# Router logits computed in transposed form (experts on partitions), evacuated by ScalarE and transposed back per token tile

A Trainium2 kernel in raw Bass, reviewed for correctness before it was run.

## The reference

~~~python
import numpy as np
import jax
import jax.numpy as jnp
def _softmax(x, axis=-1):
    return jax.nn.softmax(x, axis=axis)
def _gelu(x):
    return jax.nn.gelu(x, approximate=True)
def _silu(x):
    return jax.nn.silu(x)
def _sigmoid(x):
    return jax.nn.sigmoid(x)
def _layernorm(x, axis=-1, eps=1e-05):
    m = jnp.mean(x, axis=axis, keepdims=True)
    v = jnp.var(x, axis=axis, keepdims=True)
    return (x - m) / jnp.sqrt(v + eps)
def _scatter_add(tgt, idx, src, axis=0):
    return tgt.at[idx].add(src)
def _segment_sum(src, seg, n):
    return jax.ops.segment_sum(src, seg, n)
kernel_name = 'mk_gps_d1_gnn_r8_33d41a'
def setup_inputs(seed: int=0):
    np.random.seed(seed)
    _w = jnp.asarray
    def _rec_inputs():
        import jax
        import jax.numpy as jnp
        _gk = jax.random.key(seed)
        x = -0.0003713 + 1 * jax.random.normal(jax.random.fold_in(_gk, 1), (6250, 256), jnp.float32)
        src = jax.random.randint(jax.random.fold_in(_gk, 2), (100000,), 0, 6250, jnp.int32)
        dst = jax.random.randint(jax.random.fold_in(_gk, 3), (100000,), 0, 6250, jnp.int32)
        _o = jnp.argsort(dst, stable=True)
        src = src[_o]
        dst = dst[_o]
        return (x, src, dst)
    x, src, dst = _rec_inputs()
    def _L0_gnn_setup():
        import jax, jax.numpy as jnp
        import numpy as np
        N = 6250
        E = 100000
        DIN = 256
        DOUT = 256
        key = jax.random.key(seed)
        k1, k2, k3, k4 = jax.random.split(key, 4)
        x = jax.random.normal(k1, (N, DIN), dtype=jnp.float32)
        src = jax.random.randint(k2, (E,), 0, N, dtype=jnp.int32)
        dst = jax.random.randint(k3, (E,), 0, N, dtype=jnp.int32)
        edge_index = jnp.stack([src, dst])
        gain = 1.414
        limit = gain * np.sqrt(6.0 / (DIN + DOUT))
        W = jax.random.uniform(k4, (DIN, DOUT), dtype=jnp.float32, minval=-limit, maxval=limit)
        return {'x': x, 'W': W, 'edge_index': edge_index}
    _L0_gnn_all = _L0_gnn_setup()
    _L0_gnn_in = {k: v for k, v in _L0_gnn_all.items() if k in ('W',)}
    del _L0_gnn_all
    def _L0_mix_setup():
        import jax, jax.numpy as jnp
        import numpy as np
        D_MODEL = 256
        NUM_HEADS = 8
        DEPTH = D_MODEL // NUM_HEADS
        B, L = (32, 512)
        def _feature_map(x):
            return jax.nn.elu(x) + 1.0
        key = jax.random.key(seed)
        ks = jax.random.split(key, 9)
        sc = 1.0 / np.sqrt(D_MODEL)
        return {'x': jax.random.normal(ks[0], (B, L, D_MODEL), dtype=jnp.float32), 'wq': jax.random.normal(ks[1], (D_MODEL, D_MODEL), dtype=jnp.float32) * sc, 'bq': jnp.zeros((D_MODEL,), dtype=jnp.float32), 'wk': jax.random.normal(ks[2], (D_MODEL, D_MODEL), dtype=jnp.float32) * sc, 'bk': jnp.zeros((D_MODEL,), dtype=jnp.float32), 'wv': jax.random.normal(ks[3], (D_MODEL, D_MODEL), dtype=jnp.float32) * sc, 'bv': jnp.zeros((D_MODEL,), dtype=jnp.float32), 'wo': jax.random.normal(ks[4], (D_MODEL, D_MODEL), dtype=jnp.float32) * sc, 'bo': jnp.zeros((D_MODEL,), dtype=jnp.float32)}
    _L0_mix_all = _L0_mix_setup()
    _L0_mix_in = {k: v for k, v in _L0_mix_all.items() if k in ('wq', 'bq', 'wk', 'bk', 'wv', 'bv', 'wo', 'bo')}
    del _L0_mix_all
    def _L0_ffn_setup():
        import jax, jax.numpy as jnp
        import numpy as np
        TOP_K = 2
        LN_EPS = 1e-05
        key = jax.random.key(seed)
        ks = jax.random.split(key, 8)
        B, S, D, E, H = (16, 1024, 256, 8, 1024)
        x = jax.random.normal(ks[0], (B, S, D), dtype=jnp.float32)
        Wr = jax.random.normal(ks[1], (D, E), dtype=jnp.float32) * 0.1
        br = jnp.zeros((E,), dtype=jnp.float32)
        ln_g = jnp.ones((E, D), dtype=jnp.float32)
        ln_b = jnp.zeros((E, D), dtype=jnp.float32)
        W1 = jax.random.normal(ks[2], (E, D, H), dtype=jnp.float32) * (1.0 / np.sqrt(D))
        b1 = jnp.zeros((E, H), dtype=jnp.float32)
        W2 = jax.random.normal(ks[3], (E, H, D), dtype=jnp.float32) * (1.0 / np.sqrt(H))
        b2 = jnp.zeros((E, D), dtype=jnp.float32)
        return {'x': x, 'Wr': Wr, 'br': br, 'ln_g': ln_g, 'ln_b': ln_b, 'W1': W1, 'b1': b1, 'W2': W2, 'b2': b2}
    _L0_ffn_all = _L0_ffn_setup()
    _L0_ffn_in = {k: v for k, v in _L0_ffn_all.items() if k in ('Wr', 'br', 'ln_g', 'ln_b', 'W1', 'b1', 'W2', 'b2')}
    del _L0_ffn_all
    return {'x': x, 'src': src, 'dst': dst, 'L0_gnn_W': _L0_gnn_in['W'], 'L0_mix_wq': _L0_mix_in['wq'], 'L0_mix_bq': _L0_mix_in['bq'], 'L0_mix_wk': _L0_mix_in['wk'], 'L0_mix_bk': _L0_mix_in['bk'], 'L0_mix_wv': _L0_mix_in['wv'], 'L0_mix_bv': _L0_mix_in['bv'], 'L0_mix_wo': _L0_mix_in['wo'], 'L0_mix_bo': _L0_mix_in['bo'], 'L0_ffn_Wr': _L0_ffn_in['Wr'], 'L0_ffn_br': _L0_ffn_in['br'], 'L0_ffn_ln_g': _L0_ffn_in['ln_g'], 'L0_ffn_ln_b': _L0_ffn_in['ln_b'], 'L0_ffn_W1': _L0_ffn_in['W1'], 'L0_ffn_b1': _L0_ffn_in['b1'], 'L0_ffn_W2': _L0_ffn_in['W2'], 'L0_ffn_b2': _L0_ffn_in['b2']}
def reference(x, src, dst, L0_gnn_W, L0_mix_wq, L0_mix_bq, L0_mix_wk, L0_mix_bk, L0_mix_wv, L0_mix_bv, L0_mix_wo, L0_mix_bo, L0_ffn_Wr, L0_ffn_br, L0_ffn_ln_g, L0_ffn_ln_b, L0_ffn_W1, L0_ffn_b1, L0_ffn_W2, L0_ffn_b2):
    import jax
    import jax.numpy as jnp
    def _L0_gnn_ref(x, W, edge_index):
        import jax, jax.numpy as jnp
        import numpy as np
        N = 6250
        E = 100000
        DIN = 256
        DOUT = 256
        h = x @ W
        n = h.shape[0]
        src, dst = (edge_index[0], edge_index[1])
        mask = (src != dst).astype(h.dtype)
        loops = jnp.arange(n, dtype=src.dtype)
        fsrc = jnp.concatenate([src, loops])
        fdst = jnp.concatenate([dst, loops])
        w_cnt = jnp.concatenate([mask, jnp.ones(n, h.dtype)])
        deg = jax.ops.segment_sum(w_cnt, fdst, num_segments=n)
        dinv = jnp.where(deg > 0, jax.lax.rsqrt(deg), 0.0)
        edge_weight = dinv[fsrc] * dinv[fdst] * w_cnt
        out = jax.ops.segment_sum(edge_weight[:, None] * h[fdst], fsrc, num_segments=n)
        return out
    def _L0_mix_ref(x, wq, bq, wk, bk, wv, bv, wo, bo):
        import jax, jax.numpy as jnp
        import numpy as np
        D_MODEL = 256
        NUM_HEADS = 8
        DEPTH = D_MODEL // NUM_HEADS
        B, L = (32, 512)
        def _feature_map(x):
            return jax.nn.elu(x) + 1.0
        b, l, _ = x.shape
        q = (x @ wq + bq).reshape(b, l, NUM_HEADS, DEPTH)
        k = (x @ wk + bk).reshape(b, l, NUM_HEADS, DEPTH)
        v = (x @ wv + bv).reshape(b, l, NUM_HEADS, DEPTH)
        q = _feature_map(q)
        k = _feature_map(k)
        kv = jnp.einsum('blhd,blhe->bhde', k, v)
        k_sum = jnp.sum(k, axis=1)
        qkv = jnp.einsum('blhd,bhde->blhe', q, kv)
        normalizer = jnp.einsum('blhd,bhd->blh', q, k_sum) + 1e-06
        out = qkv / normalizer[..., None]
        out = out.reshape(b, l, D_MODEL)
        return out @ wo + bo
    def _L0_ffn_ref(x, Wr, br, ln_g, ln_b, W1, b1, W2, b2):
        import jax, jax.numpy as jnp
        import numpy as np
        TOP_K = 2
        LN_EPS = 1e-05
        B, S, D = x.shape
        N = B * S
        xt = x.reshape(N, D)
        logits = xt @ Wr + br
        probs = jax.nn.softmax(logits, axis=-1)
        top_p, top_idx = jax.lax.top_k(probs, TOP_K)
        weights = top_p / top_p.sum(axis=-1, keepdims=True)
        mu = xt.mean(axis=-1, keepdims=True)
        var = ((xt - mu) ** 2).mean(axis=-1, keepdims=True)
        xn = (xt - mu) * jax.lax.rsqrt(var + LN_EPS)
        xe = xn[None, :, :] * ln_g[:, None, :] + ln_b[:, None, :]
        h = jax.nn.gelu(jnp.einsum('end,edh->enh', xe, W1) + b1[:, None, :], approximate=False)
        y = jnp.einsum('enh,ehd->end', h, W2) + b2[:, None, :]
        y_tok = jnp.transpose(y, (1, 0, 2))
        sel = jnp.take_along_axis(y_tok, top_idx[:, :, None], axis=1)
        out = (weights[:, :, None] * sel).sum(axis=1)
        return out.reshape(B, S, D)
    edge_index = jnp.stack([src, dst])
    xn = _layernorm(x, axis=-1)
    x = x + _L0_gnn_ref(xn, L0_gnn_W, edge_index) + _L0_mix_ref(xn[None], L0_mix_wq, L0_mix_bq, L0_mix_wk, L0_mix_bk, L0_mix_wv, L0_mix_bv, L0_mix_wo, L0_mix_bo)[0]
    x = x + _L0_ffn_ref(_layernorm(x, axis=-1)[None], L0_ffn_Wr, L0_ffn_br, L0_ffn_ln_g, L0_ffn_ln_b, L0_ffn_W1, L0_ffn_b1, L0_ffn_W2, L0_ffn_b2)[0]
    return x
_drawn_inputs = setup_inputs
def setup_inputs(seed=0):
    import zlib
    import numpy as np
    out = dict(_drawn_inputs(seed))
    spreads = {'L0_mix_bq': (0.0, 0.8),
     'L0_mix_bk': (0.0, 0.8),
     'L0_mix_bv': (0.0, 0.1),
     'L0_mix_bo': (0.0, 0.1),
     'L0_ffn_br': (0.0, 0.1),
     'L0_ffn_ln_g': (1.0, 0.2),
     'L0_ffn_ln_b': (0.0, 0.1),
     'L0_ffn_b1': (0.0, 0.1),
     'L0_ffn_b2': (0.0, 0.1)}
    factors = {'L0_mix_wq': 3.548}
    for name, (base, spread) in spreads.items():
        noise = np.random.default_rng([zlib.crc32(name.encode()), seed]).standard_normal(out[name].shape)
        drawn = base * np.exp(spread * noise) if base else spread * noise
        out[name] = jnp.asarray(drawn.astype(out[name].dtype))
    for name, factor in factors.items():
        out[name] = (out[name] * factor).astype(out[name].dtype)
    return out
~~~

## The kernel before

This version passed the check below.

Parts that the change does not touch are left out, as marked.

~~~python
import concourse.bass as bass
from concourse import mybir
from contextlib import ExitStack
F32, BF16, I32, I16 = mybir.dt.float32, mybir.dt.bfloat16, mybir.dt.int32, mybir.dt.int16
ALU = mybir.AluOpType
ACT = mybir.ActivationFunctionType
AX = mybir.AxisListType
P = 128
N_NODES = 6250
D = 256
KD = D // P
NT = -(-N_NODES // P)
LAST = N_NODES - (NT - 1) * P
N_EDGES = 100000
DEPTH = 32
LN_EPS = 1e-5
EC = 784
FULL = N_EDGES // P
REST = N_EDGES - FULL * P
TPARTS, TPART = 7, NT // 7
HB = EC // NT
GT = 2
GN = GT * P
NGR = -(-NT // GT)
NBK = NGR + 1
ROW = 4
SORTN = 864
GSTEPS = 9
NG = SORTN // (8 * GSTEPS)
GV = 8 * GSTEPS
GR = GV // ROW
RPC = P // ROW
CODE = 13
MASK = (1 << 2 * CODE) - 1
FLAG = 0x40000000
PAD = NGR * GN
UNROLL = 4
BATCHES = 4
NROWS = SORTN // ROW
ROWS_MAX = (N_EDGES + (ROW - 1) * NGR * P) // ROW
CHUNKS_MAX = (ROWS_MAX + (RPC - 1) * NGR) // RPC
STEPS = -(-CHUNKS_MAX // (BATCHES * UNROLL))
CHUNKS = STEPS * BATCHES * UNROLL
CG = 8
CPAD = CG * P
E = 8
TOPK = 2
H = 1024
KH = H // P
ST = (N_NODES * TOPK - E) // P + E
SLOTS = ST * P
LGROUPS = [range(a, b) for a, b in zip((0, 6, 16, 32), (6, 16, 32, NT))]
NPAIR = (NT + 1) // 2
PICKS = TOPK * NT
PC = 14
assert EC % NT == 0 and SORTN % (8 * GSTEPS) == 0 and NT % 4 == 1 and ST % 2 == 1
CT_DVE = 14
HG = 4
# ... lines 59 to 89 left out
def gps_layer(nc, x, src, dst, src_rest, dst_rest, gnn_w, wq, bq, wkv, bkv, wo, bo,
              wr, br, ln_gT, ln_bT, w1, b1, w2, b2, out):
    ctx = ExitStack()
    with ctx:
        def sb(name, words, dt=F32):
            return ctx.enter_context(nc.sbuf_tensor(name, [P, words], dt))
        def sem(name):
            return ctx.enter_context(nc.semaphore(name))
        def dram(name, shape, dt):
            return nc.dram_tensor(name, shape, dt, kind="Internal").ap()
# ... lines 100 to 108 left out
        ACC = sb("ACC", (NT + 1) * D)
        CONST = sb("CONST", 4 * P)
        SMALL = sb("SMALL", 27 * 50)
        BIG = sb("BIG", 5650)
# ... lines 113 to 117 left out
        def grid(area, at, a, b, dt=F32):
            return piece(area, at, a * b, dt).rearrange("p (a b) -> p a b", b=b)
        ident, iota, tri, ones = (CONST[:, k * P:(k + 1) * P] for k in range(4))
        acc = grid(ACC, 0, NT + 1, D)
        def small(k, n=NT, dt=F32):
# ... lines 123 to 157 left out
        workI = piece(BIG, 4098, SORTN, I32)
        sorted_g, sorted_i = piece(BIG, 4962, GV), piece(BIG, 4962, GV, I32)
        stage_raw = [piece(BIG, 5034 + GV * s, GV, I32) for s in range(2)]
        row_at = [piece(BIG, 5178 + GR * s, GR, I32) for s in range(2)]
        row_all = piece(BIG, 5214, NROWS, I32)
        NF = SORTN - EC
        fill, fill_flat, fillI = grid(BIG, 5430, NGR, ROW - 1), piece(BIG, 5430, NF), piece(BIG, 5510, NF, I32)
        chunk_g = BIG[0:CG, 5440:5440 + P]
        chunk_w = BIG[0:CG, 5568:5568 + P // UNROLL]
        chunk_wI = BIG[0:CG, 5600:5600 + P // UNROLL].bitcast(I32)
        head_mask, wo_s = piece(W1A, S1, P), grid(W1A, S1 + P, KD, D)
        NH = P // DEPTH
        kv_ext = grid(W1A, S1 + 640, KD, P + NH)
        ksum = piece(W1A, S1 + 1152, KD)
        q_neg, q_exp, q_relu = (piece(W1A, S1 + 1200 + 256 * k, D) for k in range(3))
        mixed, mixedT = piece(W1A, S1 + 1968, D), grid(W1A, S1 + 2224, KD, P)
        q_den = piece(W1A, S1 + 2480, KD * NH)
        raw, dst_f, dst_u = piece(BIG, 0, CPAD, I32), piece(BIG, 1024, CPAD), piece(BIG, 2048, CPAD, I32)
        raw3 = grid(BIG, 0, CG, P, I32)
        src_u, lo_f = piece(BIG, 4098, CPAD, I32), piece(W2A, S2 + 2 * CHUNKS, CPAD)
        G = [grid(BIG, UNROLL * D * s, UNROLL, D) for s in range(BATCHES)]
        dst_T, lo_neg = piece(W2A, S2, CHUNKS, I32), piece(W2A, S2 + CHUNKS, CHUNKS)
        OH = [grid(area, at, UNROLL, GN) for area, at in ((BIG, 4098), (W2A, S2 + 2 * CHUNKS))]
        group_row = W2A[0:1, S2 + 2976:S2 + 2976 + CPAD // UNROLL].bitcast(I32)
        iota2 = piece(W2A, S2 + 3232, GN)
        NE = NT * E
        R0 = KD * H * 4 + E * D
        logits, pick0, pick1, both, tmp, rank, totals, runs = (grid(W1A, R0 + NE * k, NT, E) for k in range(8))
        xs2 = [grid(BIG, 512 * s, 2, D) for s in range(4)]
        x2T = [grid(BIG, 2048 + 512 * s, 2 * KD, P) for s in range(4)]
        wr_s, br_s = grid(BIG, 5448, KD, E), piece(BIG, 5464, E)
        stats2 = grid(BIG, 5150, NT, 6)
        expert_m8 = grid(BIG, 4192, NT, E)
        exp_tot, exp_tiles, exp_base, slot_e, exp_i = (piece(BIG, 4592 + 16 * k, E) for k in range(5))
        expI = piece(BIG, 4680, E, I32)
        pc_digits = grid(BIG, 0, P, PC, BF16)
        pc_at = [grid(BIG, 896 * (1 + s), P, PC, BF16) for s in range(2)]
        pc_tile = [grid(BIG, 2688 + 736 * s, ST, PC, BF16) for s in range(2)]
        pc_tokens = [grid(W1A, R0 + 8 * NE + 1472 * s, 2 * ST, PC, BF16) for s in range(2)]
        slotI, digitI = piece(BIG, 4900, PICKS, I32), piece(BIG, 5000, PICKS, I32)
        slot_at, slot_tile, pick_col = (piece(BIG, 5100 + 50 * k, PICKS, BF16) for k in range(3))
        row_1, dump_row, dump_pick = piece(BIG, 5250, 1), piece(BIG, 5251, 1), piece(BIG, 5252, 1)
        zero_row = BIG[0:1, 5260:5260 + ST].bitcast(BF16)
        row_f, tok_f, unused, unused_at, pick_f = (piece(BIG, 1600 + 110 * k, ST) for k in range(5))
        gates_T = BIG[0:NT, 5376:5376 + TOPK * P]
        slot_token, slot_row, slot_pick = piece(SMALL, 700, ST, I32), piece(SMALL, 0, ST, I32), piece(SMALL, 490, ST, I32)
        slot_eI = piece(BIG, 4690, 1, I32)
        b1_s = piece(SMALL, 600, E * KH)
        w1_buf = [grid(W1A, KD * H * s, KD, H) for s in range(4)]
        b2_all = piece(W1A, KD * H * 4, E * D)
        x_in = [piece(area, at + 256 * s, D) for area, at in ((BIG, 0), (SMALL, 820)) for s in range(2)]
        x_inT = [grid(BIG, 512 + 256 * s, KD, P) for s in range(2)]
        hidT = [grid(BIG, 3072 + H * s, KH, P) for s in range(2)]
        y_out = [piece(BIG, 5120, D), piece(BIG, 5376, D)]
        y_plain, slot_gate = piece(BIG, 1024, D), piece(BIG, 1280, ST)
        expert_row = tri[0:1, 0:P].bitcast(I32)
        B = [ctx.enter_context(nc.psum_tensor(f"B{k}", [P, 512], F32)) for k in range(8)]
        tk_v, tk_a, tk_t, tk_g, tk_s = (sem(n) for n in ("tk_v", "tk_a", "tk_t", "tk_g", "tk_s"))
        dve_steps, act_steps, pool_steps = sem("dve_steps"), sem("act_steps"), sem("pool_steps")
        consts_ready = sem("consts_ready")
        pads_set = sem("pads_set")
        edges_in, x_in_s, weights_in = sem("edges_in"), sem("x_in"), sem("weights_in")
        cleared_edges = sem("cleared_edges")
        group_of_ready, signs_ready = sem("group_of_ready"), sem("signs_ready")
        offsets_ready, rows_ready = sem("offsets_ready"), sem("rows_ready")
        bias3_in, bias3_ready = sem("bias3_in"), sem("bias3_ready")
        counts_ready, prefix_ready = sem("counts_ready"), sem("prefix_ready")
        cgroup_ready, cgroup_T, cgroup_row, cgroup_out = sem("cgroup_ready"), sem("cgroup_T"), sem("cgroup_row"), sem("cgroup_out")
        group_row_in = sem("group_row_in")
        bn_done = sem("bn_done")
        oh_ready, oh_free = sem("oh_ready"), sem("oh_free")
        std_in, std_out = sem("std_in"), sem("std_out")
        norm_ready = sem("norm_ready")
        xn_ready, t_ready, xnT_ready = sem("xn_ready"), sem("t_ready"), sem("xnT_ready")
        kv_ready, hq_ready, kvfm_ready, kv_done, proj_out = (
            sem("kv_ready"), sem("hq_ready"), sem("kvfm_ready"), sem("kv_done"), sem("proj_out"))
        sums_done = sem("sums_done")
        stage_ready, scat = sem("stage_ready"), [sem("scat0"), sem("scat1")]
        table_ready, table_out = sem("table_ready"), sem("table_out")
        wo_in, kvbd_ready = sem("wo_in"), sem("kvbd_ready")
        q_terms, q_ps, q_mixed, q_mixedT_ps, q_mixedT, q_out, q_added = (
            sem("q_terms"), sem("q_ps"), sem("q_mixed"), sem("q_mixedT_ps"), sem("q_mixedT"), sem("q_out"), sem("q_added"))
        raw_in, unpacked, unp_T, unp_out, dst_known = sem("raw_in"), sem("unpacked"), sem("unp_T"), sem("unp_out"), sem("dst_known")
        gath, onehot_ready, seg, added = (
            [[sem(f"gath{s}_{k}") for k in range(UNROLL // 2)] for s in range(BATCHES)], sem("onehot_ready"), sem("seg"), sem("added"))
        w1_in, w2_in, lnb_in, b2_in = [sem(f"w1_in{s}") for s in range(4)], sem("w2_in"), sem("lnb_in"), sem("b2_in")
        router_in, norm2_ready = sem("router_in"), sem("norm2_ready")
        x2T_ps, x2T_ready, logit_ps = sem("x2T_ps"), sem("x2T_ready"), sem("logit_ps")
        res_ready, pc_rows = sem("res_ready"), sem("pc_rows")
        pick_ready, gap_ready, gap_exp, ranks_ps, places_ready = (
            sem("pick_ready"), sem("gap_ready"), sem("gap_exp"), sem("ranks_ps"), sem("places_ready"))
        slot_e_ready, slot_e_out, slot_e_in = sem("slot_e_ready"), sem("slot_e_out"), sem("slot_e_in")
        xs_ready, xs_out = sem("xs_ready"), [sem(f"xs_out{s}") for s in range(4)]
        pc_ready, pc_used, tokens_ps, slots_ready, zero_ready = sem("pc_ready"), sem("pc_used"), sem("tokens_ps"), sem("slots_ready"), sem("zero_ready")
        gates_ready, gates_T_ps, gates_T_ready, gates_out = sem("gates_ready"), sem("gates_T_ps"), sem("gates_T_ready"), sem("gates_out")
        rows_known, gate_in, sums_set = sem("rows_known"), [sem(f"gate_in{s}") for s in range(4)], sem("sums_set")
        xs_in, xsT_ps, xsT_ready = [sem(f"xs_in{s}") for s in range(4)], sem("xsT_ps"), sem("xsT_ready")
        hid_ps, hid_ready = sem("hid_ps"), sem("hid_ready")
        y_ps, y_free, y_ready, y_sent = sem("y_ps"), sem("y_free"), sem("y_ready"), [sem("y_sent0"), sem("y_sent1")]
        o_sent = sem("o_sent")
        block = ctx.enter_context(nc.Block())
        @block.sync
        def _(sp):
            sp.dma_start(srcI[:, 0:FULL], src).then_inc(edges_in, 16)
            sp.dma_start(dstI[:, 0:FULL], dst).then_inc(edges_in, 16)
            sp.wait_ge(pads_set, 1)
            with nc.allow_non_contiguous_dma(reason="one edge per partition"):
                sp.dma_start(srcI[0:REST, FULL:FULL + 1], src_rest).then_inc(edges_in, 16)
                sp.dma_start(dstI[0:REST, FULL:FULL + 1], dst_rest).then_inc(edges_in, 16)
            sp.dma_start(bias_in3[:, 0:2 * D], bkv.to_broadcast([3, 2 * D])).then_inc(bias3_in, 16)
            sp.dma_start(bias_in3[:, 2 * D:3 * D], bo.to_broadcast([3, D])).then_inc(bias3_in, 16)
            sp.dma_start(xr[:, 0:NT - 1, :], x[0:(NT - 1) * P, :].rearrange("(t p) d -> p t d", p=P)).then_inc(x_in_s, 16)
            sp.dma_start(xr[0:LAST, NT - 1, :], x[(NT - 1) * P:N_NODES, :]).then_inc(x_in_s, 16)
            sp.dma_start(wkv_s, wkv.rearrange("(k p) n -> p k n", p=P)).then_inc(weights_in, 16)
            sp.dma_start(gw_s, gnn_w.rearrange("(k p) n -> p k n", p=P)).then_inc(weights_in, 16)
            sp.dma_start(wq_s, wq.rearrange("(k p) n -> p k n", p=P)).then_inc(weights_in, 16)
            sp.dma_start(bqc, bq).then_inc(weights_in, 16)
            sp.wait_ge(consts_ready, 1)
            sp.dma_start(edge_rows.rearrange("(p a) r -> p (a r)", p=P).rearrange("p (m z) -> p m z", z=D),
                         zeros.bitcast(I32).rearrange("p (m z) -> p m z", m=1).to_broadcast([P, CPAD * P // P // D, D])
                         ).then_inc(cleared_edges, 16)
# ... lines 279 to 293 left out
            sp.dma_start(group_row, chunk_groups.rearrange("(o n) -> o n", o=1)).then_inc(group_row_in, 16)
            sp.dma_start(wr_s, wr.rearrange("(k p) e -> p k e", p=P)).then_inc(router_in, 16)
            sp.dma_start(br_s, br.to_broadcast([P, E])).then_inc(router_in, 16)
            sp.wait_ge(q_added, NT)
# ... lines 298 to 302 left out
            sp.wait_ge(added, BATCHES * STEPS * UNROLL)
            for j in range(NPAIR):
                n = min(2, NT - 2 * j)
                sp.wait_ge(xs_ready, 2 * j + n)
                sp.dma_start(token_x[2 * j * P:(2 * j + n) * P, :].rearrange("(t p) d -> p t d", p=P), xs2[j % 4][:, 0:n, :]
# ... lines 308 to 339 left out
        def _(pool):
# ... lines 341 to 343 left out
            pool.sem_inc(consts_ready, 1)
            ch.add(pool.memset(ident, 0.0))
            ch.add(pool.memset(tri, 1.0))
            ch.add(pool.memset(ones, 1.0))
# ... lines 348 to 351 left out
            ch.sync()
            ch.add(pool.affine_select(out=ident, in_=ident, compare_op=ALU.not_equal, fill=1.0, base=0,
                                      pattern=[[-1, P]], channel_multiplier=1))
            ch.add(pool.affine_select(out=tri, in_=tri, compare_op=ALU.is_gt, fill=0.0, base=0,
# ... lines 356 to 400 left out
            for s in range(4):
                pool.wait_ge(xs_out[s], 16 * ((NPAIR + 3 - s) // 4))
            def gather_x(t):
                if t >= 4:
# ... lines 405 to 432 left out
        def _(dve):
# ... lines 434 to 625 left out
            def unpacked_half(k):
                dve.wait_ge(unp_T, k + 1)
                n = min(512, CHUNKS - 512 * (k % 2))
                to = (dst_T, lo_neg)[k // 2][:, 512 * (k % 2):512 * (k % 2) + n]
                ch.add(dve.tensor_copy(to, B[k][:, 0:n]) if k < 2 else ts(to, B[k][:, 0:n], -1.0, ALU.mult))
# ... lines 631 to 721 left out
            ch.link(dve.tensor_copy(expert_m8, slot_e.unsqueeze(1).to_broadcast(full)))
            dve.wait_ge(logit_ps, NT)
            dve.wait_ge(router_in, 32)
            ch.link(tt(logits, B[4][:, 0:NE].rearrange("p (t e) -> p t e", e=E), unscale.unsqueeze(2).to_broadcast(full), ALU.mult))
# ... lines 726 to 728 left out
            for k, (top, pick) in enumerate(((best, pick0), (second, pick1))):
                ch.link(dve.tensor_reduce(top, logits, axis=AX.X, op=ALU.max))
                ch.link(tt(tmp, logits, top.unsqueeze(2).to_broadcast(full), ALU.is_equal))
                ch.link(tt(tmp, tmp, expert_m8, ALU.mult))
                ch.link(dve.tensor_reduce(which, tmp, axis=AX.X, op=ALU.min))
                ch.link(tt(pick, expert_m8, which.unsqueeze(2).to_broadcast(full), ALU.is_equal))
                if k == 0:
# ... lines 736 to 776 left out
            for s in range(4):
                dve.wait_ge(xs_out[s], 16 * ((NPAIR + 3 - s) // 4))
            ch.add(dve.tensor_copy(pick_col, iota[:, 0:PICKS]))
            ch.add(ts(row_1, pcol, 1.0, ALU.add))
# ... lines 781 to 866 left out
        def _(act):
            ch = Chain(act, act_steps)
            def cp(o, i, fn=ACT.Copy, **kw):
                return nc.scalar.activation(o, i, fn, **kw)
            act.wait_ge(group_of_ready, 1)
            for k in range(NGR - CT_DVE + 1):
                cp(sign_scratch[k % 2], group_of, ACT.Sign, bias=sign_bias[:, k:k + 1], accum_out=signs[:, k:k + 1])
                if k:
                    act.drain()
            act.sem_inc(signs_ready, 1)
            act.wait_ge(std_in, 1)
            cp(col[12][:, 0:NT], col[10][:, 0:NT], ACT.Sqrt).then_inc(std_out, 1)
            act.wait_ge(norm_ready, 1)
            act.wait_ge(weights_in, 64)
            def normalize(t, s):
                when(act, tk_a, t_ready, t - 1)
                xt = xr[:, bass.ds(t, 1), :].rearrange("p o d -> p (o d)")
                cp(xn[s], xt, ACT.Identity, scale=rstd[:, bass.ds(t, 1)], bias=nmr[:, bass.ds(t, 1)]).then_inc(xn_ready, 1)
            def transposed(t, s):
                when(act, tk_a, t_ready, t + 1)
                when(act, tk_a, hq_ready, t - 1)
                cp(xnT[s], B[0][:, s * D:(s + 1) * D].rearrange("p (g n) -> p g n", g=KD)).then_inc(xnT_ready, 1)
            def keys_values(t):
                when(act, tk_a, kv_ready, t + 1)
                when(act, tk_a, kv_done, t)
                cp(ka, B[1][:, 0:D], ACT.Relu, scale=-1.0)
                cp(kc, B[1][:, 0:D], ACT.Relu)
                act.drain()
                cp(kb, ka, ACT.Exp, scale=-1.0)
                m = mask[:, bass.ds(t, 1)]
                cp(vbuf[:, :, 0:P], B[1][:, D:2 * D].rearrange("p (g n) -> p g n", g=KD), scale=m)
                cp(vbuf[:, 0, P:P + 1], m)
                cp(vbuf[:, 1, P:P + 1], m)
                act.drain()
                act.sem_inc(kvfm_ready, 1)
            def features_queries(t):
                when(act, tk_a, hq_ready, t + 1)
                cp(acc[:, bass.ds(t, 1), :].rearrange("p o d -> p (o d)"), B[2][:, 0:D])
                for g in range(KD):
                    last = cp(q_all[:, g, bass.ds(t * P, P)], B[2][:, D + g * P:D + (g + 1) * P], ACT.Identity,
                              bias=bqc[:, g:g + 1])
                last.then_inc(proj_out, 1)
# ... lines 909 to 922 left out
            act.wait_ge(std_in, 2)
            cp(col[12][:, 0:NT], col[9][:, 0:NT], ACT.Sqrt).then_inc(std_out, 1)
            act.wait_ge(wo_in, 16)
            def query_terms(t, part):
                qt = q_all[:, :, bass.ds(t * P, P)]
                g3 = lambda a: a.rearrange("p (g n) -> p g n", g=KD)
                if part == 0:
                    when(act, tk_a, q_ps, t)
                    cp(g3(q_neg), qt, ACT.Relu, scale=-1.0)
                elif part == 1:
                    cp(g3(q_relu), qt, ACT.Relu)
                else:
                    act.drain()
                    cp(q_exp, q_neg, ACT.Exp, scale=-1.0).then_inc(q_terms, 1)
            def transposed_mix(t):
                when(act, tk_a, q_mixedT_ps, t + 1)
                when(act, tk_a, q_out, t)
                cp(mixedT, B[4][:, 0:D].rearrange("p (g n) -> p g n", g=KD)).then_inc(q_mixedT, 1)
            def onehots(n, h):
                when(act, tk_a, seg, (n - 1) * UNROLL)
                for u in range(UNROLL):
                    cp(OH[h % 2][:, u, :], iota2, ACT.Abs, bias=lo_neg[:, bass.ds(n * UNROLL + u, 1)])
                act.drain()
                cp(OH[h % 2], OH[h % 2], ACT.Relu, scale=-1.0, bias=ones[:, 0:1]).then_inc(onehot_ready, 1)
            def index_step(i):
                for h in range(BATCHES):
                    if h == 3 and (not isinstance(i, int) or i > 0):
                        transposed_mix(i - 1)
                    if h < 3 and (not isinstance(i, int) or i < NT):
                        query_terms(i, h)
                    onehots(i * BATCHES + h, h)
            act.wait_ge(unp_out, 1)
            index_step(0)
            with act.Fori(1, NT) as i:
                index_step(i)
            index_step(NT)
            with act.Fori(NT + 1, STEPS) as i:
                for h in range(BATCHES):
                    onehots(i * BATCHES + h, h)
            def transposed_x2(j):
                n = min(2, NT - 2 * j)
                act.wait_ge(x2T_ps, j + 1)
                if j >= 4:
                    act.wait_ge(logit_ps, 2 * (j - 4) + 2)
                cp(x2T[j % 4][:, 0:n * KD, :], B[j % 4][:, 0:n * D].rearrange("p (g n) -> p g n", n=P)).then_inc(x2T_ready, 1)
            def roots(k):
                part = slice(LGROUPS[k].start, LGROUPS[k].stop)
                act.wait_ge(std_in, k + 3)
                cp(stat_root[:, :, part], stat_in[:, :, part], ACT.Sqrt).then_inc(std_out, 1)
            roots(0)
            for k, g in enumerate(LGROUPS):
                act.wait_ge(norm2_ready, k + 1)
                for t in g:
                    j = t // 2
                    if t % 2 == 0 and j >= 4:
                        act.wait_ge(x2T_ps, j - 3)
                        act.wait_ge(xs_out[j % 4], 16 * (j // 4))
                    cp(xs2[j % 4][:, t % 2, :], acc[:, t, :], ACT.Identity, scale=rstd2[:, t:t + 1], bias=nmr2[:, t:t + 1]
                       ).then_inc(xs_ready, 1)
                    if t % 2 == 1 and t >= 3:
                        transposed_x2(t // 2 - 1)
                    if t == g.stop - 3 and k + 1 < len(LGROUPS):
                        roots(k + 1)
            transposed_x2(NPAIR - 2)
            transposed_x2(NPAIR - 1)
            for t in range(NT):
                last = cp(acc[:, t, :], acc[:, t, :], scale=dinv[:, t:t + 1])
            last.then_inc(res_ready, 1)
            act.wait_ge(gap_ready, 1)
            cp(gate1, col[11][:, 0:NT], ACT.Exp).then_inc(gap_exp, 1)
            for g in range(PICKS // PC):
                act.wait_ge(pc_ready, 2 * g + 1)
                if g >= 2:
                    act.wait_ge(pc_used, g - 1)
                cp(pc_tokens[g % 2][:, ST:2 * ST, :], pc_tile[g % 2], scale=row_1).then_inc(pc_rows, 1)
            act.wait_ge(lnb_in, 48)
            act.wait_ge(slot_e_in, 16)
            def expert(t, s):
                e = nc.scalar.value_load(expert_row[0:1, bass.ds(t, 1)], min_val=0, max_val=E - 1)
                when(act, tk_a, hid_ps, t + 1)
                when(act, tk_a, y_ps, t - 1)
                for c in range(KH):
                    last = cp(hidT[s][:, c, :], B[2 * s + c // 4][:, c % 4 * P:(c % 4 + 1) * P], ACT.Gelu,
                              bias=b1_s[:, bass.ds(e * KH + c, 1)])
                last.then_inc(hid_ready, 1)
            for t in range(4):
                expert(t, t % 2)
            with act.Fori(1, ST // 4 - 1) as i:
                for s in range(4):
                    expert(i * 4 + s, s % 2)
            for t in range(ST - 5, ST):
                expert(t, t % 2)
        @block.tensor
        def _(pe):
            mm = nc.tensor.matmul
            pe.wait_ge(consts_ready, 2)
            pe.wait_ge(counts_ready, 1)
            mm(B[6][:, 0:NBK], tri, col[2][:, 0:NBK], start=True, stop=True)
            mm(B[6][:, 64:64 + NBK], ones, col[2][:, 0:NBK], start=True, stop=True).then_inc(prefix_ready, 1)
            pe.wait_ge(bias3_ready, 1)
            pe.wait_ge(weights_in, 64)
            zb = zeros.bitcast(BF16)
            mm(B[3][:, 0:P + 1], zeros[:, 0:P], zeros[:, 0:P + 1], start=True, stop=False)
            mm(B[4][:, 0:P + 1], zeros[:, 0:P], zeros[:, 0:P + 1], start=True, stop=False)
            mm(B[5][:, 0:NT], zb[:, 0:P], zb[:, 0:NT], start=True, stop=False)
            def transpose_x(t, s):
                when(pe, tk_t, xn_ready, t + 1)
                when(pe, tk_t, xnT_ready, t - 1)
                for k in range(KD):
                    last = nc.tensor.transpose(B[0][:, s * D + k * P:s * D + (k + 1) * P], xn[s][:, k * P:(k + 1) * P], ident)
                last.then_inc(t_ready, 1)
            def keys_values(t, s):
                when(pe, tk_t, xnT_ready, t + 1)
                when(pe, tk_t, kvfm_ready, t)
                mm(B[1][:, :], ones_b, bias3[:, 0:2 * D], start=True, stop=False)
                for k in range(KD):
                    last = mm(B[1][:, :], xnT[s][:, k, :], wkv_s[:, k, :], start=False, stop=k == KD - 1)
                last.then_inc(kv_ready, 1)
            def features_queries(t, s):
                when(pe, tk_t, proj_out, t)
                for k in range(KD):
                    mm(B[2][:, 0:D], xnT[s][:, k, :], gw_s[:, k, :], start=k == 0, stop=k == KD - 1)
                for g in range(KD):
                    for k in range(KD):
                        last = mm(B[2][:, D + g * P:D + (g + 1) * P], wq_s[:, k, g * P:(g + 1) * P], xnT[s][:, k, :],
                                  start=k == 0, stop=k == KD - 1)
                last.then_inc(hq_ready, 1)
            def sum_kv(t):
                when(pe, tk_t, kvfm_ready, t + 1)
                for g in range(KD):
                    for kk in (kb, kc):
                        last = mm(B[3 + g][:, 0:P + 1], kk[:, g * P:(g + 1) * P], vbuf[:, g, :], start=False, stop=False)
                last.then_inc(kv_done, 1)
            def project(t, s):
# ... lines 1057 to 1063 left out
            def histogram(t, s):
                when(pe, tk_t, oh_ready, t + 1)
                for b in range(HB):
                    last = mm(B[5][:, 0:NT], oh_lo[s][:, :, b], oh_hi[s][:, :, b], start=False, stop=False)
                last.then_inc(oh_free, 1)
            transpose_x(0, 0)
# ... lines 1070 to 1075 left out
            for t in range(NT - HG, NT):
                histogram(t, t % 2)
            mm(B[3][:, 0:P + 1], zeros[:, 0:P], zeros[:, 0:P + 1], start=False, stop=True)
            mm(B[4][:, 0:P + 1], zeros[:, 0:P], zeros[:, 0:P + 1], start=False, stop=True)
            mm(B[5][:, 0:NT], zb[:, 0:P], zb[:, 0:NT], start=False, stop=True).then_inc(sums_done, 1)
            pe.wait_ge(cgroup_ready, 1)
            nc.tensor.transpose(B[6][0:CG, 128:256], col[10][:, 0:CG], ident).then_inc(cgroup_T, 1)
            for k in range(4):
                pe.wait_ge(unpacked, k // 2 + 1)
                f = (dst_f, lo_f)[k // 2]
                for j in range(4):
                    c = (k % 2) * 4 + j
                    last = nc.tensor.transpose(B[k][:, j * P:(j + 1) * P], f[:, c * P:(c + 1) * P], ident)
                last.then_inc(unp_T, 1)
            pe.wait_ge(unp_out, 1)
            pe.wait_ge(kvbd_ready, 1)
            pe.wait_ge(wo_in, 16)
            def query_products(t):
                when(pe, tk_t, q_terms, t + 1)
                for g in range(KD):
                    for k, term in enumerate((q_exp, q_relu)):
                        last = mm(B[5][:, g * D:g * D + P + NH], term[:, g * P:(g + 1) * P], kv_ext[:, g, :],
                                  start=k == 0, stop=k == 1)
                last.then_inc(q_ps, 1)
            def transpose_mix(t):
                when(pe, tk_t, q_mixed, t + 1)
                for g in range(KD):
                    last = nc.tensor.transpose(B[4][:, g * P:(g + 1) * P], mixed[:, g * P:(g + 1) * P], ident)
                last.then_inc(q_mixedT_ps, 1)
            def mix_out(t):
                when(pe, tk_t, q_mixedT, t + 1)
                when(pe, tk_t, q_added, t)
                mm(B[7][:, 0:D], ones_b, bias3[:, 2 * D:3 * D], start=True, stop=False)
                mm(B[7][:, 0:D], ident, xr[:, bass.ds(t, 1), :].rearrange("p o d -> p (o d)"), start=False, stop=False)
                for g in range(KD):
                    last = mm(B[7][:, 0:D], mixedT[:, g, :], wo_s[:, g, :], start=False, stop=g == KD - 1)
                last.then_inc(q_out, 1)
            def sum_chunks(n, h):
                when(pe, tk_t, onehot_ready, n + 1)
                for u in range(UNROLL):
# ... lines 1116 to 1118 left out
                    for k in range(GT):
                        last = mm(B[u][:, k * D:(k + 1) * D], OH[h % 2][:, u, k * P:(k + 1) * P], G[h][:, u, :],
                                  start=True, stop=True)
                    last.then_inc(seg, 1)
            def sum_step(i):
                attend = not isinstance(i, int) or i < NT
                sum_chunks(i * BATCHES, 0)
                if attend:
                    query_products(i)
                sum_chunks(i * BATCHES + 1, 1)
                if not isinstance(i, int) or i > 0:
                    mix_out(i - 1)
                sum_chunks(i * BATCHES + 2, 2)
                if attend:
                    transpose_mix(i)
                sum_chunks(i * BATCHES + 3, 3)
            sum_step(0)
            with pe.Fori(1, NT) as i:
                sum_step(i)
            sum_step(NT)
            with pe.Fori(NT + 1, STEPS) as i:
                for h in range(BATCHES):
                    sum_chunks(i * BATCHES + h, h)
            pe.wait_ge(router_in, 32)
            def transpose_x2(j):
                n = min(2, NT - 2 * j)
                pe.wait_ge(xs_ready, 2 * j + n)
                if j >= 4:
                    pe.wait_ge(x2T_ready, j - 3)
                for k in range(n * KD):
                    last = nc.tensor.transpose(B[j % 4][:, k * P:(k + 1) * P], xs2[j % 4][:, k // KD, k % KD * P:(k % KD + 1) * P], ident)
                last.then_inc(x2T_ps, 1)
            def router_product(j):
                pe.wait_ge(x2T_ready, j + 1)
                for t in range(2 * j, min(2 * j + 2, NT)):
                    for k in range(KD):
                        last = mm(B[4][:, t * E:(t + 1) * E], x2T[j % 4][:, t % 2 * KD + k, :], wr_s[:, k, :],
                                  start=k == 0, stop=k == KD - 1)
                    last.then_inc(logit_ps, 1)
            transpose_x2(0)
            for j in range(NPAIR):
                if j + 1 < NPAIR:
                    transpose_x2(j + 1)
                router_product(j)
            pe.wait_ge(pick_ready, 1)
            flat = both.rearrange("p t e -> p (t e)")
            mm(B[2][:, 0:NE], tri, flat, start=True, stop=True)
            mm(B[3][:, 0:NE], ones, flat, start=True, stop=True).then_inc(ranks_ps, 1)
            pe.wait_ge(zero_ready, 1)
            mm(B[5][:, 0:2 * ST], zero_row[:, 0:P], zero_row[:, 0:2 * ST], start=True, stop=False)
            for g in range(PICKS // PC):
                pe.wait_ge(pc_ready, 2 * g + 2)
                pe.wait_ge(pc_rows, g + 1)
                for c in range(PC):
                    last = mm(B[5][:, 0:2 * ST], pc_at[g % 2][:, :, c], pc_tokens[g % 2][:, :, c], start=False, stop=False)
                last.then_inc(pc_used, 1)
            mm(B[5][:, 0:2 * ST], zero_row[:, 0:P], zero_row[:, 0:2 * ST], start=False, stop=True).then_inc(tokens_ps, 1)
            pe.wait_ge(gates_ready, 1)
            for c, gate in enumerate((gate0, gate1)):
                last = nc.tensor.transpose(B[6][0:NT, c * P:(c + 1) * P], gate, ident)
            last.then_inc(gates_T_ps, 1)
            pe.wait_ge(slot_e_in, 16)
            pe.wait_ge(w2_in, 16)
            def expert_of(t):
                return nc.tensor.value_load(expert_row[0:1, bass.ds(t, 1)], min_val=0, max_val=E - 1)
            def inputs(t, s):
                when(pe, tk_t, xs_in[s], (t - s) * 4 + 16)
                when(pe, tk_t, xsT_ready, t - 1)
                for k in range(KD):
                    last = nc.tensor.transpose(B[6][:, s % 2 * D + k * P:s % 2 * D + (k + 1) * P],
                                               x_in[s][:, k * P:(k + 1) * P], ident)
                last.then_inc(xsT_ps, 1)
            def first_product(t, s4):
                s = s4 % 2
                when(pe, tk_t, xsT_ready, t + 1)
                when(pe, tk_t, w1_in[s4], (t - s4) * 4 + 16)
                when(pe, tk_t, hid_ready, t - 1)
                for c in range(KH):
                    for k in range(KD):
                        last = mm(B[2 * s + c // 4][:, c % 4 * P:(c % 4 + 1) * P], w1_buf[s4][:, k, c * P:(c + 1) * P],
                                  x_inT[s][:, k, :], start=k == 0, stop=k == KD - 1)
                last.then_inc(hid_ps, 1)
            def second_product(t, s):
# ... lines 1202 to 1204 left out
                for k in range(KH):
                    last = mm(B[7][:, 0:D], hidT[s][:, k, :], W2A[:, bass.ds(e * (KH * D) + k * D, D)],
                              start=k == 0, stop=k == KH - 1)
                last.then_inc(y_ps, 1)
# ... lines 1209 to 1224 left out
def kernel(x, src, dst, L0_gnn_W, L0_mix_wq, L0_mix_bq, L0_mix_wk, L0_mix_bk, L0_mix_wv, L0_mix_bv, L0_mix_wo,
# ... lines 1226 to 1243 left out
    args = [nc.dram_tensor(k, a.shape, mybir.dt.from_np(a.dtype), kind="ExternalInput").ap() for k, a in arrays.items()]
    out = nc.dram_tensor("out_dram", (N_NODES, D), F32, kind="ExternalOutput").ap()
# ... lines 1246 to 1249 left out
~~~

## The change

The router product used to stream only E=8 columns per matmul with a fresh 128-column x2T load each time. The new version makes `wr_s` the stationary operand and streams up to 256 tokens at once into `B[5 + j % 2][0:E, ...]`. ScalarE copies the [8, 256] result to a double-buffered `logits_T`, and TensorE transposes each 128-token half into the same `B[4]` columns as before. Everything after `logit_ps` reaches NT is meant to stay unchanged.

~~~diff
--- before.py
+++ after.py
@@ -186,8 +186,9 @@
         xs2 = [grid(BIG, 512 * s, 2, D) for s in range(4)]
         x2T = [grid(BIG, 2048 + 512 * s, 2 * KD, P) for s in range(4)]
         wr_s, br_s = grid(BIG, 5448, KD, E), piece(BIG, 5464, E)
         stats2 = grid(BIG, 5150, NT, 6)
+        logits_T = [BIG[0:E, 4592 + D * k:4592 + D * (k + 1)] for k in range(2)]
         expert_m8 = grid(BIG, 4192, NT, E)
         exp_tot, exp_tiles, exp_base, slot_e, exp_i = (piece(BIG, 4592 + 16 * k, E) for k in range(5))
         expI = piece(BIG, 4680, E, I32)
         pc_digits = grid(BIG, 0, P, PC, BF16)
@@ -242,8 +243,9 @@
             [[sem(f"gath{s}_{k}") for k in range(UNROLL // 2)] for s in range(BATCHES)], sem("onehot_ready"), sem("seg"), sem("added"))
         w1_in, w2_in, lnb_in, b2_in = [sem(f"w1_in{s}") for s in range(4)], sem("w2_in"), sem("lnb_in"), sem("b2_in")
         router_in, norm2_ready = sem("router_in"), sem("norm2_ready")
         x2T_ps, x2T_ready, logit_ps = sem("x2T_ps"), sem("x2T_ready"), sem("logit_ps")
+        logitT_ps, logitT_ready = sem("logitT_ps"), sem("logitT_ready")
         res_ready, pc_rows = sem("res_ready"), sem("pc_rows")
         pick_ready, gap_ready, gap_exp, ranks_ps, places_ready = (
             sem("pick_ready"), sem("gap_ready"), sem("gap_exp"), sem("ranks_ps"), sem("places_ready"))
         slot_e_ready, slot_e_out, slot_e_in = sem("slot_e_ready"), sem("slot_e_out"), sem("slot_e_in")
@@ -962,10 +964,16 @@
             def transposed_x2(j):
                 n = min(2, NT - 2 * j)
                 act.wait_ge(x2T_ps, j + 1)
                 if j >= 4:
-                    act.wait_ge(logit_ps, 2 * (j - 4) + 2)
+                    act.wait_ge(logitT_ps, j - 3)
                 cp(x2T[j % 4][:, 0:n * KD, :], B[j % 4][:, 0:n * D].rearrange("p (g n) -> p g n", n=P)).then_inc(x2T_ready, 1)
+            def transposed_logits(j):
+                n = min(2, NT - 2 * j)
+                act.wait_ge(logitT_ps, j + 1)
+                if j >= 2:
+                    act.wait_ge(logit_ps, 2 * (j - 2) + 2)
+                cp(logits_T[j % 2][:, 0:n * P], B[5 + j % 2][0:E, 0:n * P]).then_inc(logitT_ready, 1)
             def roots(k):
                 part = slice(LGROUPS[k].start, LGROUPS[k].stop)
                 act.wait_ge(std_in, k + 3)
                 cp(stat_root[:, :, part], stat_in[:, :, part], ACT.Sqrt).then_inc(std_out, 1)
@@ -980,12 +988,17 @@
                     cp(xs2[j % 4][:, t % 2, :], acc[:, t, :], ACT.Identity, scale=rstd2[:, t:t + 1], bias=nmr2[:, t:t + 1]
                        ).then_inc(xs_ready, 1)
                     if t % 2 == 1 and t >= 3:
                         transposed_x2(t // 2 - 1)
+                        if t >= 5:
+                            transposed_logits(t // 2 - 2)
                     if t == g.stop - 3 and k + 1 < len(LGROUPS):
                         roots(k + 1)
             transposed_x2(NPAIR - 2)
+            transposed_logits(NPAIR - 3)
             transposed_x2(NPAIR - 1)
+            transposed_logits(NPAIR - 2)
+            transposed_logits(NPAIR - 1)
             for t in range(NT):
                 last = cp(acc[:, t, :], acc[:, t, :], scale=dinv[:, t:t + 1])
             last.then_inc(res_ready, 1)
             act.wait_ge(gap_ready, 1)
@@ -1148,19 +1161,29 @@
                 for k in range(n * KD):
                     last = nc.tensor.transpose(B[j % 4][:, k * P:(k + 1) * P], xs2[j % 4][:, k // KD, k % KD * P:(k % KD + 1) * P], ident)
                 last.then_inc(x2T_ps, 1)
             def router_product(j):
+                n = min(2, NT - 2 * j)
                 pe.wait_ge(x2T_ready, j + 1)
+                if j >= 2:
+                    pe.wait_ge(logitT_ready, j - 1)
+                for k in range(KD):
+                    last = mm(B[5 + j % 2][0:E, 0:n * P], wr_s[:, k, :], x2T[j % 4][:, k:n * KD:KD, :],
+                              start=k == 0, stop=k == KD - 1)
+                last.then_inc(logitT_ps, 1)
+            def token_logits(j):
+                pe.wait_ge(logitT_ready, j + 1)
                 for t in range(2 * j, min(2 * j + 2, NT)):
-                    for k in range(KD):
-                        last = mm(B[4][:, t * E:(t + 1) * E], x2T[j % 4][:, t % 2 * KD + k, :], wr_s[:, k, :],
-                                  start=k == 0, stop=k == KD - 1)
-                    last.then_inc(logit_ps, 1)
+                    nc.tensor.transpose(B[4][:, t * E:(t + 1) * E], logits_T[j % 2][:, t % 2 * P:(t % 2 + 1) * P], ident[0:E, 0:E]
+                                        ).then_inc(logit_ps, 1)
             transpose_x2(0)
             for j in range(NPAIR):
                 if j + 1 < NPAIR:
                     transpose_x2(j + 1)
                 router_product(j)
+                if j > 0:
+                    token_logits(j - 1)
+            token_logits(NPAIR - 1)
             pe.wait_ge(pick_ready, 1)
             flat = both.rearrange("p t e -> p (t e)")
             mm(B[2][:, 0:NE], tri, flat, start=True, stop=True)
             mm(B[3][:, 0:NE], ones, flat, start=True, stop=True).then_inc(ranks_ps, 1)
~~~

## The check

The check is the build for the chip, then a run in the instruction-level simulator with its race detector on. The run must end, and the outputs must be finite and agree with the reference within bounds. The ways it can end:

A. it passes
B. a data race: two accesses to the same memory (SBUF, PSUM or DRAM) that nothing orders, a PSUM bank conflict among them
C. a semaphore race: a wait that different increments can meet, or an increment or clear that is not ordered with a wait and can change what the wait sees
D. deadlock or hang: instructions wait on each other for ever, whether the build finds the cycle, the simulator stops, or the run times out
E. NaN or inf turns up in an output or on the way
F. wrong values: finite, but they differ from the reference by more than the check allows
G. a read of memory that was never written or still holds another tile's data, or an access out of bounds
H. the build refuses the kernel: no space, an operand or instruction that the hardware rules do not allow, or a check of the builder such as low-precision accumulation
I. the chip stops the program with an error

## The review, before the run

**Semaphore counts.** `logitT_ps` and `logitT_ready` each rise once per pair, to 25. `logit_ps` still rises once per tile, to 49.
- `transposed_x2(j)` now waits for `logitT_ps` at j-3, so product j-4 has finished reading `x2T[j % 4]`.
- `router_product(j)` waits for `logitT_ready` at j-1, so ScalarE has emptied that PSUM bank of pair j-2.
- `transposed_logits(j)` waits for `logit_ps` at 2(j-2)+2, so the transposes of pair j-2 have read that half of `logits_T`.

All three are exact.

**Deadlock.** At t=2m+1 ScalarE runs `transposed_x2(m-1)`, then `transposed_logits(m-2)`. The second needs `router_product(m-2)`. On TensorE that follows `transpose_x2(m-1)` and `token_logits(m-4)`, whose inputs ScalarE has already supplied. The tail runs x2(23), logits(22), x2(24), logits(23), logits(24), which closes with 25 of each. No cycle found.

**PSUM.** Pairs alternate between `B[5]` and `B[6]`, and 256 fp32 columns fit one bank. Their attention and prefix uses end before `norm2_ready`. The later `B[5]` and `B[6]` uses follow `token_logits(24)`, which waits for the last evacuation. VectorE reads the logits in `B[4]` only after `dve.wait_ge(logit_ps, NT)`. Nothing accumulates across the transposes, so clearing written-bits is harmless.

**Shapes and numerics.** `x2T[j % 4][:, k:n * KD:KD, :]` selects slices {0,2} or {1,3}, and one slice when n=1. This matches the old `t % 2 * KD + k`. The transpose takes [8,128] with `ident[0:E, 0:E]` and gives [128,8]. All of it is fp32. The 2-D output against a 3-D moving operand is a small build risk.

**The SBUF home of `logits_T`.** Buffer 0 is BIG[0:8, 4592:4848] and buffer 1 is BIG[0:8, 4848:5104].
- `x2T` ends at 4096, `expert_m8` spans 4192 to 4584, and `stats2` starts at 5150. These are clear.
- The old `OH[0]` (4098 to 5122) is finished before `norm2_ready`.
- `slotI` and `digitI` appear to be used only after the logits.
- The `exp_*` pieces start at 4592 with stride 16. `slot_e` is the fourth, at 4640 to 4648, so its eight columns on partitions 0 to 7 lie inside buffer 0.

`slot_e` is already live in this phase. VectorE executes `ch.link(dve.tensor_copy(expert_m8, slot_e.unsqueeze(1).to_broadcast(full)))` on the line immediately before `dve.wait_ge(logit_ps, NT)`. The wait that would order it after the router pipeline therefore comes too late.

In the other direction, ScalarE's only waits that trace back to VectorE here are `std_in` and `norm2_ready`. VectorE must have raised `norm2_ready` to 4 earlier in its stream, or the logits could never finish. So the copy out of `slot_e` comes after the last event that ScalarE can see.

With numbers: `roots(3)` is issued at t=29, after `transposed_logits(12)`, so VectorE's wait on `std_out` can cover pairs up to 12. Pair 13 uses buffer 1. Pairs 14, 16, ..., 24 use buffer 0 and run after `norm2_ready` reaches 4. Each executes `cp(logits_T[j % 2][:, 0:n * P], ...)` across columns 4640 to 4648. Nothing orders those writes against VectorE's read of `slot_e`.

The instruction that fills `slot_e` is not shown. If it sits just before the copy, it races too. If it sits earlier, the early pairs overwrite it.

In practice VectorE probably reaches the copy microseconds before pair 14, so the values may come out right. A detector that follows synchronisation rather than timing still reports the pair. If ScalarE won, `expert_m8` would be wrong on partitions 0 to 7 and the expert picks there would break.

The place that deserves the least trust is the address 4592 chosen for `logits_T`.

Chances: A 12%, B 75%, C 1%, D 2%, E 1%, F 3%, G 1%, H 5%, I 0%.

Forecast: B

## The result

The version failed with a data race.

~~~text
RaceCondition: Single-core race (core 0)
WRITE(BIG) without proper synchronization with prior op READ(BIG) which is PE instruction #3907, but this WRITE is only synchronized with PE instructions through #3898.
Prior Instruction I-11289 :  PE Matmult wait:S[logitT_ready]>=13 out=[dt.float32@B4_set+192:[[512, 128], [1, 8]]] in=[dt.float32@CONST_set:[[512, 8], [1, 8]], dt.float32@BIG_set+4592:[[5650, 8], [1, 128]]] start_tensor_calc=True stop_tensor_calc=True is_transpose=True tile_size=(32, 128) tile_position=(0, 0)  update:S[logit_ps]++1
Current Instruction I-7314 : DVE TensorScalarPtr wait:S[dve_steps]>=91 out=[dt.float32@BIG_set+4640:[[5650, 128], [1, 8]]] in=[dt.float32@CONST_set+128:[[512, 128], [1, 8]], -8] op0=AluOpType.add reverse0=False op1=AluOpType.bypass reverse1=False apply_transpose=False is_tensor_scalar_addr=False is_scalar_tensor_tensor=False is_tensor_tensor_scan=False negate_second_output=False  update:S[dve_steps]++1
~~~

## The repair

A later version passed the same check. Against the failing version:

~~~diff
--- before.py
+++ after.py
@@ -181,19 +181,19 @@
         group_row = W2A[0:1, S2 + 2976:S2 + 2976 + CPAD // UNROLL].bitcast(I32)
         iota2 = piece(W2A, S2 + 3232, GN)
         NE = NT * E
         R0 = KD * H * 4 + E * D
         logits, pick0, pick1, both, tmp, rank, totals, runs = (grid(W1A, R0 + NE * k, NT, E) for k in range(8))
         xs2 = [grid(BIG, 512 * s, 2, D) for s in range(4)]
         x2T = [grid(BIG, 2048 + 512 * s, 2 * KD, P) for s in range(4)]
         wr_s, br_s = grid(BIG, 5448, KD, E), piece(BIG, 5464, E)
         stats2 = grid(BIG, 5150, NT, 6)
-        logits_T = [BIG[0:E, 4592 + D * k:4592 + D * (k + 1)] for k in range(2)]
+        logits_T = [W1A[0:E, R0 + 8 * NE + D * k:R0 + 8 * NE + D * (k + 1)] for k in range(2)]
         expert_m8 = grid(BIG, 4192, NT, E)
         exp_tot, exp_tiles, exp_base, slot_e, exp_i = (piece(BIG, 4592 + 16 * k, E) for k in range(5))
         expI = piece(BIG, 4680, E, I32)
         pc_digits = grid(BIG, 0, P, PC, BF16)
         pc_at = [grid(BIG, 896 * (1 + s), P, PC, BF16) for s in range(2)]
         pc_tile = [grid(BIG, 2688 + 736 * s, ST, PC, BF16) for s in range(2)]
         pc_tokens = [grid(W1A, R0 + 8 * NE + 1472 * s, 2 * ST, PC, BF16) for s in range(2)]
         slotI, digitI = piece(BIG, 4900, PICKS, I32), piece(BIG, 5000, PICKS, I32)
         slot_at, slot_tile, pick_col = (piece(BIG, 5100 + 50 * k, PICKS, BF16) for k in range(3))
~~~

## Why

The fault is the home given to the new buffers: `logits_T = [BIG[0:E, 4592 + D * k:4592 + D * (k + 1)] for k in range(2)]`. Buffer 0 is BIG columns 4592 to 4847 on partitions 0 to 7. The `exp_*` line places five pieces from 4592 with stride 16, so `slot_e`, the fourth, is columns 4640 to 4647. Those eight columns belong to both.

The two accesses in the message can be read off directly.

- **The write.** VectorE writes `BIG_set+4640`, 128 partitions by 8, from `CONST_set+128` (`iota`) plus -8. That fills `slot_e` with e - 8, which the shown line `ch.link(dve.tensor_copy(expert_m8, slot_e.unsqueeze(1).to_broadcast(full)))` then spreads. The filling line itself is left out above.
- **The read.** TensorE transposes `BIG_set+4592`, 8 partitions by 128, into `B4_set+192`. Since 192 = 24 * E, this is tile 24, the first half of pair 12. The wait `logitT_ready>=13` agrees, and 12 % 2 = 0 gives buffer 0.

The instruction numbers show where ordering stops. ScalarE issues `roots(3)` at t = 29, just after `transposed_logits(12)`, which waits for `logitT_ps` to reach 13. A VectorE wait on that `std_out` therefore covers TensorE through `router_product(12)`.

TensorE then issues:

1. two transposes of `token_logits(11)`;
2. four of `transpose_x2(14)`;
3. two matmuls of `router_product(13)`;
4. the first transpose of `token_logits(12)`.

That first transpose is the ninth instruction, and 3907 - 3898 = 9. So #3898 fits the last matmul of `router_product(12)`, if only matmuls and transposes are numbered. The VectorE wait lies in left-out lines, so this is an inference from an exact fit.

In the lines shown, VectorE's next wait on this work is `dve.wait_ge(logit_ps, NT)`, which stands after the `expert_m8` copy and so after the `slot_e` write. Nothing holds the write back until tile 24 has been transposed.

The same overlap leaves more accesses unordered. ScalarE's evacuations of pairs 14, 16, ..., 24 write columns 4640 to 4647, and nothing shown orders them with the copy that reads `slot_e`. Whether they are ordered with the `slot_e` write depends on whether that left-out line stands before or after the fourth `norm2_ready` increment. The run stopped at one pair, so these were not reported.

The repair changes one line. It moves both buffers to W1A at `R0 + 8 * NE`, which is 10240 + 3136 = 13376, so they end at 13888. They no longer share bytes with `slot_e`. This cures the fault rather than quieting the checker: the reported race was over those bytes, and no semaphore is touched.

The new space is shared with `pc_tokens[0]`. TensorE's last read of `logits_T` is the transpose that brings `logit_ps` to NT. VectorE waits for that before it forms `logits`, and the picks and digit rows depend on them. The lines that write the first half of `pc_tokens`, and the value of `S1` for older W1A pieces, are left out. The passing run vouches for both.

All semaphores, PSUM banks and engine code are the same in the passing version, so none of them caused the failure. Buffer 1 did not overlap `slot_e`; it moves with its twin. Whether the failing version's numbers would have come out right is not settled.

## On a chip

It can do harm on a chip, depending on timing: a late TensorE read would see e' - 8 values in place of the logits of eight tokens, and a ScalarE evacuation landing between the `slot_e` write and the copy would put logits into `expert_m8` on partitions 0 to 7. This rests on the code and on the Trainium skill's "Trainium Architecture — The Big Picture", which says that engines run independently and that unsynchronised access to the same memory is a real hazard. In the simulated run the reported read came before the write, so that pair alone did no damage there.

## The review in hindsight

The forecast was right and named the cause. The deciding step was working out `slot_e` at 4640 to 4648 inside buffer 0, then seeing that the `expert_m8` copy stands before `dve.wait_ge(logit_ps, NT)`.

It has one real flaw, about the first unordered access. The review wrote "VectorE's wait on `std_out` can cover pairs up to 12" and went on to ScalarE's writes from pair 14. That treats a pair as finished once ScalarE has evacuated it. Its last reader is `token_logits(j)` on TensorE, which the loop issues only after `router_product(j + 1)`.

For pair 12 that read lies beyond what `transposed_logits(12)` has waited for, so pair 12 already races. The tool reported exactly that access, against the `slot_e` write that the review covered conditionally, with "If it sits just before the copy, it races too."

## What to carry to other kernels

When a new scratch buffer is placed by hand in a shared area, list every piece whose columns it overlaps and find the first write of each, including constants prepared ahead of a wait. A neighbour that belongs to the next phase may be filled before the wait that opens that phase. Count a buffer as free only after its last reader, on whatever engine that is, and check that the other engine's wait reaches that reader rather than the producer or an intermediate copy.
